# A change to a kernel

A Trainium2 kernel in raw Bass for eight cores. Each change is traced through the code before it is run; then its result is given, and at the end why.

## The inputs

From the reference program:

~~~python
kernel_name = 'mk_seq_preln_d1_jaxref_1024_9ae068'
~~~

The reference program's inputs, by name, type and shape, before any split over the cores:

~~~text
L0_attn_hidden_states: float32 [8, 4096, 1024]
L0_attn_W_qkv: float32 [1024, 4096]
L0_attn_W_g: float32 [1024, 2048]
L0_attn_W_proj: float32 [2048, 1024]
L0_attn_decay: float32 [8]
L0_ffn_ln_g: float32 [1024]
L0_ffn_ln_b: float32 [1024]
L0_ffn_bn_g: float32 [1024]
L0_ffn_bn_b: float32 [1024]
L0_ffn_bn_mean: float32 [1024]
L0_ffn_bn_var: float32 [1024]
L0_ffn_Wr: float32 [1024, 8]
L0_ffn_br: float32 [8]
L0_ffn_W_down: float32 [8, 1024, 64]
L0_ffn_b_down: float32 [8, 64]
L0_ffn_W_up: float32 [8, 64, 1024]
L0_ffn_b_up: float32 [8, 1024]
~~~

## The kernel

This version passes the check below. Parts that the changes do not touch are left out, as marked.

~~~python
import contextlib
import numpy as np
import ml_dtypes
import concourse.bass as bass
import concourse.mybir as mybir
from concourse.bass_utils import run_bass_kernel_spmd
F32 = mybir.dt.float32
BF16 = mybir.dt.bfloat16
I32 = mybir.dt.int32
AF = mybir.ActivationFunctionType
ALU = mybir.AluOpType
AX = mybir.AxisListType
T, D, HH = 4096, 1024, 8
NT = T // 128
KF = D // 128
# ... lines 16 to 22 stand in the diff
        if i < NT:
            order += [(nb, i) for nb in range(4)]
        if i >= 2:
            order += [("p0", i - 2), ("p1", i - 2)]
# ... lines 27 to 35 stand in the diff
    d_x = nc.dram_tensor("x", [NT, 128, D], F32, kind="ExternalInput").ap()
    d_w = nc.dram_tensor("wqkvg", [128, NB, KF, 512], F32, kind="ExternalInput").ap()
    d_wp = nc.dram_tensor("wproj", [128, 16, D], F32, kind="ExternalInput").ap()
    d_tabs = nc.dram_tensor("tabs", [NT, 2, 128, 1024], BF16, kind="ExternalInput").ap()
    d_ident = nc.dram_tensor("ident_d", [128, 128], BF16, kind="ExternalInput").ap()
# ... lines 41 to 47 stand in the diff
    w_sb = A("w_sb", [128, NB, KF, 512], BF16)
    wp_sb = A("wp_sb", [128, 16, D], BF16)
    x_sb = [A(f"x{i}", [128, D], F32) for i in range(4)]
    tabq = A("tabq", [128, 1024], BF16)
    tabk = A("tabk", [128, 1024], BF16)
    z_sb = A("z_sb", [128, D], BF16)
    zT = [A(f"zT{i}", [128, D], BF16) for i in range(2)]
# ... lines 55 to 58 left out
    qr = A("qr", [128, 1024], BF16)
    kr = [A(f"kr{i}", [128, 1024], BF16) for i in range(2)]
    qT = A("qT", [128, 1024], BF16)
    kT = A("kT", [128, 1024], BF16)
# ... lines 63 to 65 left out
    ao = aog[:, 0, :]
    ggT = aog[:, 1, :]
# ... lines 68 to 71 left out
    ident = A("ident", [128, 128], BF16)
    tri = A("tri", [128, 128], BF16)
    cst = A("cst", [128, C_N], F32)
# ... lines 75 to 92 left out
    a_t = A("a_t", [128, NT], F32)
    na_t = A("na_t", [128, NT], F32)
# ... lines 95 to 99 left out
    sm = A("sm", [128, 40], F32)
    idx = A("idx", [128, 2], I32)
    gb = A("gb", [64, 2], F32)
    xs2 = ([w_sb[:, t // 2, (t % 2) * 4:(t % 2) * 4 + 4, :].rearrange("p k n -> p (k n)").bitcast(F32)
            for t in range(24)]
           + [wp_sb[:, 2 * (t - 24):2 * (t - 24) + 2, :].rearrange("p k n -> p (k n)").bitcast(F32)
              for t in range(24, 28)]
           + [x_sb[t % 4][:] for t in range(28, 32)])
# ... lines 108 to 116 stand in the diff
    PA = [nc.alloc_psum_tensor(f"PA{i}", [128, 512], F32) for i in range(3)]
    PT = [nc.alloc_psum_tensor(f"PT{i}", [128, 1024], BF16) for i in range(2)]
    PS = nc.alloc_psum_tensor("PS", [128, 512], F32)
    PO = [nc.alloc_psum_tensor(f"PO{i}", [128, 512], F32) for i in range(2)]
    PY = [PA[0], PA[1], PO[0], PO[1]]
    names = ["cst", "ld", "pows", "cset", "mask", "bnr", "cab",
# ... lines 123 to 130 stand in the diff
             "h_mm", "relu", "y_mm", "y_add", "out_st"]
    names += [f"w_in{i}" for i in range(NB)] + [f"wp_in{i}" for i in range(4)]
    names += [f"x_in{i}" for i in range(4)] + [f"xp_out{i}" for i in range(4)]
    names += ["tabq_in", "tabk_in"] + [f"xq_in{t}" for t in range(28)]
    def a_free(n):
        if n < 3:
            return None
        nb, t = A_ORDER[n - 3]
# ... lines 139 to 144 stand in the diff
        S = {n: stack.enter_context(nc.semaphore(n)) for n in names}
        block = stack.enter_context(nc.Block())
        @block.sync
        def _(E):
            E.dma_start(out=x_sb[0][:], in_=d_x[0]).then_inc(S["x_in0"], 16)
            E.dma_start(out=cst[:], in_=d_cst).then_inc(S["cst"], 16)
            E.dma_start(out=ident[:], in_=d_ident).then_inc(S["cst"], 16)
            E.dma_start(out=tri[:], in_=d_tri).then_inc(S["cst"], 16)
# ... lines 153 to 163 left out
            def tr_z(t):
                E.wait_ge(S["z"], t + 1)
                if t >= 2:
                    E.wait_ge(S["a_mm"], A_SEQ[(11, t - 2)] + 1)
                E.dma_start_transpose(out=zT[t % 2][:].rearrange("p (k n) -> p k n", n=128), in_=z_sb[:]
                                      ).then_inc(S[f"zT{t % 2}"], 16)
            def tr_q(t):
                E.wait_ge(S["qr"], t + 1)
                if t > 0:
                    E.wait_ge(S["o_mm"], 4 * t)
                E.dma_start_transpose(out=qT[:].rearrange("p (k n) -> p k n", n=128), in_=qr[:]
                                      ).then_inc(S["qT"], 16)
            def tr_k(t):
                E.wait_ge(S["kr"], t + 1)
                if t > 0:
                    E.wait_ge(S["s_mm"], 2 * t)
                E.dma_start_transpose(out=kT[:].rearrange("p (k n) -> p k n", n=128), in_=kr[t % 2][:]
                                      ).then_inc(S["kT"], 16)
            def tr_g(t, h):
                E.wait_ge(S["gg"], 2 * t + h + 1)
                if t > 0 and h == 0:
# ... lines 185 to 198 stand in the diff
                if i >= 1:
                    tr_g(i - 1, 0)
                    tr_g(i - 1, 1)
                if i >= 2 and i + 2 < NT:
                    load_x(i + 2)
            for t in range(24):
# ... lines 205 to 212 stand in the diff
                E.dma_start(out=xs2[t], in_=d_xp[t]).then_inc(S[f"xq_in{t}"], 16)
            for t in range(NT):
                E.wait_ge(S["y_add"], 2 * t + 2)
                E.dma_start(out=d_out[t], in_=xs2[t]).then_inc(S["out_st"], 16)
            E.wait_ge(S["out_st"], 16 * NT)
        @block.gpsimd
        def _(E):
# ... lines 220 to 223 left out
            def load_wp(j):
                E.wait_ge(S[f"w_in{6 + j}"], 16)
                E.dma_start(out=wp_sb[:, 4 * j:4 * j + 4], in_=d_wp[:, 4 * j:4 * j + 4]
                            ).then_inc(S[f"wp_in{j}"], 16)
            def ln1(t):
                E.wait_ge(S["mv1"], t + 1)
                E.tensor_scalar(r1t[:], mv1[:, 1:2], EPS, None, ALU.add).then_inc(S["r1t"], 1)
# ... lines 231 to 234 left out
            def gn(t):
                E.wait_ge(S["gmv"], t + 1)
                E.tensor_tensor(gve[:], gmv[:, :, 1], e2[:], ALU.add).then_inc(S["gve"], 1)
# ... lines 238 to 241 left out
            def ln2(t):
                E.wait_ge(S["mv2"], t + 1)
                E.tensor_scalar(a2t[:], mv2[:, 1:2], 1.0 + EPS, EPS * EPS, ALU.mult, ALU.add
                                ).then_inc(S["a2t"], 1)
                E.wait_ge(S["a2t"], t + 1)
                E.tensor_tensor(a_t[:, t:t + 1], a2t[:], nhalf[:, 0:1], ALU.pow).then_inc(S["a2r"], 1)
                E.wait_ge(S["a2r"], t + 1)
                E.tensor_scalar(na_t[:, t:t + 1], mv2[:, 0:1], a_t[:, t:t + 1], -1.0, ALU.mult, ALU.mult
# ... lines 250 to 255 left out
            E.wait_ge(S["cst"], 48)
            E.tensor_scalar(ct[:], cst[:, C_BNV:C_BNV + 8], EPS, None, ALU.add).then_inc(S["cset"], 1)
# ... lines 258 to 260 left out
            E.tensor_scalar(e2[:], e2[:], EPS, None, ALU.mult).then_inc(S["cset"], 1)
            E.wait_ge(S["cset"], 3)
            for nb in range(6, NB):
# ... lines 264 to 271 left out
                if i >= 2:
                    ln2(i - 2)
            E.wait_ge(S["idx"], 1)
            E.indirect_dma_start(out=wd_f, out_offset=None, in_=d_wd,
# ... lines 276 to 282 stand in the diff
            def block_qkvg(t, nb):
                n = A_SEQ[(nb, t)]
# ... lines 285 to 291 stand in the diff
                for k in range(KF):
                    mm = E.matmul(PA[n % 3][:], zT[t % 2][:, k * 128:(k + 1) * 128], w_sb[:, nb, k, :],
                                  start=(k == 0), stop=(k == KF - 1))
# ... lines 295 to 301 stand in the diff
                    for j in range(4):
                        E.wait_ge(S[f"wp_in{j}"], 16)
                sem, val = a_free(n)
                E.wait_ge(S[sem], val)
                for vt in range(16):
# ... lines 307 to 324 stand in the diff
                    h = 4 * s + hh
                    mm = E.matmul(PS[:, hh * 128:(hh + 1) * 128], kT[:, h * 128:(h + 1) * 128],
                                  qT[:, h * 128:(h + 1) * 128], start=True, stop=True)
                mm.then_inc(S["s_mm"], 1)
            def outputs(t, p):
                E.wait_ge(S["sT"], 2 * t + p // 2 + 1)
                if p == 0:
                    E.wait_ge(S["a_ev"], NB * t + 8)
                if t > 0:
                    E.wait_ge(S["st"], 4 * t)
                if p >= 2:
                    E.wait_ge(S["ao"], 4 * t + p - 1)
                for hh in range(2):
# ... lines 338 to 340 left out
                    if t > 0:
                        mm = E.matmul(PO[p % 2][:, hh * 256:(hh + 1) * 256], qT[:, h * 128:(h + 1) * 128],
                                      U[:, h * 256:(h + 1) * 256], start=False, stop=True)
                mm.then_inc(S["o_mm"], 1)
            def state(t, p):
                if p < 2:
                    E.wait_ge(S["ao"], 4 * t + 3 + p)
                else:
                    E.wait_ge(S["st"], 4 * t + p - 1)
                for hh in range(2):
                    h = 2 * p + hh
                    mm = E.matmul(PO[p % 2][:, hh * 256:(hh + 1) * 256],
                                  kr[t % 2][:, h * 128:(h + 1) * 128],
# ... lines 354 to 359 stand in the diff
                    if i >= 1:
                        outputs(i - 1, nb)
                if i >= 2:
                    block_proj(i - 2, 0)
                    block_proj(i - 2, 1)
                for nb in range(4, 8):
                    block_qkvg(i, nb)
# ... lines 367 to 373 stand in the diff
                scores(i, 1)
            for p in range(4):
                outputs(NT - 1, p)
            block_proj(NT - 2, 0)
# ... lines 378 to 386 stand in the diff
            E.wait_ge(S["xadd"], 2 * NT)
            for k in range(KF):
# ... lines 389 to 403 stand in the diff
                mm = E.matmul(PA[2][0:64, 32:33], wd_f[:, k * 64:(k + 1) * 64],
                              cst[:, C_LNB + k:C_LNB + k + 1], start=(k == 0), stop=(k == KF - 1))
            mm.then_inc(S["b_mm"], 1)
            def h_mm(g):
                E.wait_ge(S["zt2"], 4 * g + 4)
# ... lines 409 to 413 left out
                for k in range(KF):
                    mm = E.matmul(PS[0:64, :], wd_bf[:, k * 64:(k + 1) * 64], zt2[g % 3][:, k, :],
                                  start=(k == 0), stop=(k == KF - 1))
                mm.then_inc(S["h_mm"], 1)
            def y_mm(t):
                g = t // 4
                if t % 4 == 0:
# ... lines 421 to 427 stand in the diff
                    m = 2 * t + n
# ... lines 429 to 435 stand in the diff
            for t in range(NT):
                if t % 4 == 0 and t > 0 and t // 4 + 1 < 8:
                    h_mm(t // 4 + 1)
                y_mm(t)
                if t + 12 < NT:
                    ty(t + 12)
        @block.vector
        def _(E):
# ... lines 444 to 449 left out
                E.wait_ge(S["bst"], t + 1)
                if t > 0:
                    E.wait_ge(S["r1"], t)
                E.bn_aggr(mv1[:], bst[:].rearrange("p a b -> p (a b)")).then_inc(S["mv1"], 1)
# ... lines 454 to 460 stand in the diff
                sv = src[:].rearrange("p (h two r) -> p h two r", two=2, r=64)
                c4 = tab[:, 0:512].rearrange("p (h r) -> p h r", r=64).unsqueeze(2).broadcast_to([128, 8, 2, 64])
                s4 = tab[:, 512:1024].rearrange("p (h r) -> p h r", r=64).unsqueeze(2).broadcast_to([128, 8, 2, 64])
                t1 = rt1[:].rearrange("p (h two r) -> p h two r", two=2, r=64)
                t2 = rt2[:].rearrange("p (h two r) -> p h two r", two=2, r=64)
                dv = dst[:].rearrange("p (h two r) -> p h two r", two=2, r=64)
                E.tensor_tensor(t1, sv, c4, ALU.mult)
                E.tensor_tensor(t2, sv, s4, ALU.mult).then_inc(S[half], 1)
                E.wait_ge(S[half], t + 1)
                E.tensor_tensor(dv[:, :, 0], t1[:, :, 0], t2[:, :, 1], ALU.subtract)
                E.tensor_tensor(dv[:, :, 1], t1[:, :, 1], t2[:, :, 0], ALU.add).then_inc(S[done], 1)
            def rotq(t):
                E.wait_ge(S["a_ev"], NB * t + 2)
# ... lines 474 to 480 stand in the diff
                E.wait_ge(S["tabk_in"], 16 * (t + 1))
# ... lines 482 to 488 stand in the diff
                if t > 0 and p == 0:
                    E.wait_ge(S["gmv"], t)
                E.bn_stats(gst[:, 2 * p, :], ao[:, p * 512:p * 512 + 256])
                E.bn_stats(gst[:, 2 * p + 1, :], ao[:, p * 512 + 256:p * 512 + 512]).then_inc(S["gst"], 1)
# ... lines 493 to 499 left out
            def gn_apply(t, half):
                E.wait_ge(S["grs"], t + 1)
                for h in range(4 * half, 4 * half + 4):
                    last = E.tensor_scalar(ao[:, h * 256:(h + 1) * 256], ao[:, h * 256:(h + 1) * 256],
                                           gmv[:, h, 0:1], grs[:, h:h + 1], ALU.subtract, ALU.mult)
                last.then_inc(S["gna"], 1)
            def gating(t, half):
                E.wait_ge(S["gna"], 2 * t + half + 1)
                E.wait_ge(S["a_ev"], NB * t + 12)
                s = slice(half * 1024, (half + 1) * 1024)
                E.tensor_tensor(ao[:, s], ao[:, s], gate[:, t % 2, s], ALU.mult).then_inc(S["gg"], 1)
            def x_add(t, h):
                n = A_SEQ[(f"p{h}", t)]
                s = slice(h * 512, (h + 1) * 512)
                E.wait_ge(S["a_mm"], n + 1)
                E.tensor_tensor(x_sb[t % 4][:, s], PA[n % 3][:], x_sb[t % 4][:, s], ALU.add
# ... lines 516 to 526 left out
            def z_sum(t):
# ... lines 528 to 532 left out
                E.scalar_tensor_tensor(zacc[:], x_sb[t % 4][:], a_t[:, t:t + 1], zacc[:],
                                       ALU.mult, ALU.add).then_inc(S["zacc"], 1)
            def state(t, p):
                E.wait_ge(S["kv_mm"], 4 * t + p + 1)
                if t > 0:
                    E.wait_ge(S["st"], 4 * (t - 1) + p + 1)
                for hh in range(2):
# ... lines 540 to 544 left out
                    else:
                        last = E.scalar_tensor_tensor(u, u, dc[:, h:h + 1], kv, ALU.mult, ALU.add)
                last.then_inc(S["st"], 1)
            def masked(t, s):
                E.wait_ge(S["s_mm"], 2 * t + s + 1)
                if t > 0:
                    E.wait_ge(S["o_mm"], 4 * (t - 1) + 2 * s + 2)
                E.tensor_tensor(sT[:, s * 512:(s + 1) * 512], PS[:], mask[:, s * 512:(s + 1) * 512],
                                ALU.mult).then_inc(S["sT"], 1)
# ... lines 554 to 557 left out
            E.wait_ge(S["cst"], 48)
            E.wait_ge(S["pows"], 4)
            for h in range(HH):
                E.tensor_scalar(mask[:, h * 128:(h + 1) * 128], tri[:], ndc[:, h:h + 1], None, ALU.mult
                                ).then_inc(S["mask"], 1)
            E.wait_ge(S["bnr"], 1)
            E.tensor_tensor(cA[:], cA[:], cst[:, C_BNG:C_BNG + 8], ALU.mult).then_inc(S["cab"], 1)
            E.tensor_sub(cB[:], cst[:, C_LNB:C_LNB + 8], cst[:, C_BNM:C_BNM + 8]).then_inc(S["cab"], 1)
            E.wait_ge(S["cab"], 2)
            E.tensor_tensor(cB[:], cB[:], cA[:], ALU.mult).then_inc(S["cab"], 1)
            E.tensor_tensor(cA[:], cA[:], cst[:, C_LNG:C_LNG + 8], ALU.mult).then_inc(S["cab"], 1)
            E.wait_ge(S["cab"], 4)
# ... lines 570 to 575 stand in the diff
                if 1 <= i <= NT:
                    gn_stats(i - 1, 0)
                    gn_stats(i - 1, 1)
                if i < NT:
# ... lines 580 to 582 left out
                    gn_stats(i - 1, 3)
                    gn_aggr(i - 1)
                if i < NT:
                    rotk(i)
# ... lines 587 to 592 stand in the diff
                    gating(NT - 1, 1)
                if i >= 2:
                    x_add(i - 2, 0)
                if 1 <= i < NT:
# ... lines 597 to 609 left out
                    state(i - 1, 2)
                    state(i - 1, 3)
                if i < NT:
                    masked(i, 0)
# ... lines 614 to 637 stand in the diff
            E.wait_ge(S["cab"], 5)
            E.scalar_tensor_tensor(zb[:], PA[2][:, 0:8], sm[:, 0:1], cA[:], ALU.add, ALU.mult
                                   ).then_inc(S["zb0"], 1)
            E.wait_ge(S["zb0"], 1)
            E.tensor_add(zb[:], zb[:], cB[:]).then_inc(S["zb"], 1)
            norm2(9)
            E.wait_ge(S["lg_mm"], 1)
            E.tensor_tensor(sm[:, 8:16], PA[2][:, 16:24], cst[:, C_BR:C_BR + 8], ALU.add
                            ).then_inc(S["lg"], 1)
            E.wait_ge(S["lg"], 1)
            E.reduce_max(sm[:, 1:2], sm[:, 8:16], AX.X).then_inc(S["mx"], 1)
            E.wait_ge(S["mx"], 1)
            E.tensor_scalar(sm[:, 2:3], sm[:, 1:2], -1.0, None, ALU.mult).then_inc(S["nmx"], 1)
            E.wait_ge(S["ex"], 1)
            E.tensor_scalar(sm[:, 24:32], sm[:, 16:24], 1.0, None, ALU.is_ge).then_inc(S["oh"], 1)
            E.wait_ge(S["oh"], 1)
            E.tensor_tensor(sm[:, 32:40], sm[:, 24:32], cst[:, C_EROW:C_EROW + 8], ALU.mult
                            ).then_inc(S["ohm"], 1)
            E.wait_ge(S["ohm"], 1)
# ... lines 657 to 663 stand in the diff
            E.reciprocal(sm[:, 5:6], sm[:, 4:5]).then_inc(S["gbc"], 1)
            norm2(11)
            E.wait_ge(S["wd_in"], 16)
            E.tensor_tensor(wd_bf.rearrange("p (k n) -> p k n", n=64),
                            wd_f.rearrange("p (k n) -> p k n", n=64),
                            cst[:, C_LNG:C_LNG + 8].unsqueeze(2).broadcast_to([128, 8, 64]), ALU.mult
                            ).then_inc(S["wd_bf"], 1)
            E.wait_ge(S["wu_in"], 16)
            E.wait_ge(S["b_mm"], 1)
            E.tensor_tensor(gb[:, 0:1], PA[2][0:64, 32:33], wu_f[0:64, 1024:1025], ALU.add
                            ).then_inc(S["bsum"], 1)
# ... lines 675 to 687 stand in the diff
                E.wait_ge(S["y_mm"], m + 1)
                if n == 0:
# ... lines 690 to 703 stand in the diff
                if nb < 4:
                    if t > 0 and nb % 2 == 0:
                        E.wait_ge(S["qr" if nb == 0 else "kr"], t)
                    dst = (qn if nb < 2 else kn)[:, (nb % 2) * 512:(nb % 2 + 1) * 512]
                    E.activation(dst, PA[n % 3][:], AF.Copy).then_inc(S["a_ev"], 1)
                elif nb < 8:
                    if t >= 2 and nb == 4:
                        E.wait_ge(S["kv_mm"], 4 * (t - 1))
                    h = 2 * (nb - 4)
                    E.activation(v_sb[:, t % 2, h * 256:(h + 1) * 256], PA[n % 3][:, 0:256], AF.Copy,
                                 scale=dneg[:, h:h + 1])
                    E.activation(v_sb[:, t % 2, (h + 1) * 256:(h + 2) * 256], PA[n % 3][:, 256:512],
                                 AF.Copy, scale=dneg[:, h + 1:h + 2]).then_inc(S["a_ev"], 1)
                else:
                    if t >= 2 and nb == 8:
                        E.wait_ge(S["gg"], 2 * (t - 1))
                    E.activation(gate[:, t % 2, (nb - 8) * 512:(nb - 7) * 512], PA[n % 3][:], AF.Silu
                                 ).then_inc(S["a_ev"], 1)
            def ev_o(t, p):
                E.wait_ge(S["o_mm"], 4 * t + p + 1)
                if t > 0 and p == 0:
                    E.wait_ge(S["ggT0"], 16 * t)
                    E.wait_ge(S["ggT1"], 16 * t)
                E.activation(ao[:, p * 512:(p + 1) * 512], PO[p % 2][:], AF.Copy).then_inc(S["ao"], 1)
            E.wait_ge(S["cst"], 48)
            E.activation(ld[:], cst[:, C_DEC:C_DEC + 8], AF.Ln).then_inc(S["ld"], 1)
            E.wait_ge(S["ld"], 1)
            E.activation(dneg[:], ld[:], AF.Exp, scale=cst[:, C_J:C_J + 1]).then_inc(S["pows"], 1)
            E.activation(e2[:], ld[:], AF.Exp, scale=cst[:, C_J2:C_J2 + 1]).then_inc(S["pows"], 1)
# ... lines 733 to 738 stand in the diff
                    if i >= 1:
# ... lines 740 to 747 stand in the diff
                if t < 28:
                    E.wait_ge(S[f"xq_in{t}"], 16)
                E.wait_ge(S["a2"], t + 1)
# ... lines 751 to 757 stand in the diff
            def ev_y(t):
                g = t // 4
                E.wait_ge(S["ty_mm"], t + 1)
                if t % 4 == 0:
                    if g == 0:
                        E.wait_ge(S["o_mm"], 4 * NT)
                        E.wait_ge(S["kv_mm"], 4 * (NT - 1))
                    elif g == 1:
                        E.wait_ge(S["gg"], 2 * NT)
                    elif g == 2:
                        E.wait_ge(S["a_mm"], A_SEQ[("p1", NT - 1)] + 1)
# ... lines 769 to 775 stand in the diff
                if g == 0:
                    E.wait_ge(S["gb"], 1)
                    E.wait_ge(S["o_mm"], 4 * NT)
                if g >= 2:
                    E.wait_ge(S["y_mm"], 8 * (g - 1))
# ... lines 781 to 812 stand in the diff
    return nc
def _host_constants():
    bf = ml_dtypes.bfloat16
    QK_DIM, SCALE_BASE = 1024, 512.0
    dim_half = QK_DIM // 2
    base_scale = ((np.arange(0, QK_DIM, 2) + 0.4 * QK_DIM) / (1.4 * QK_DIM)).astype(np.float64)
    pos = np.arange(T, dtype=np.float64)
    scale = (base_scale[None, :] ** (pos[:, None] / SCALE_BASE))
    inv_freq = 1.0 / 10000.0 ** (np.arange(dim_half) / dim_half)
    sinus = pos[:, None] * inv_freq[None, :]
    sin, cos = np.sin(sinus), np.cos(sinus)
    dkinv = (QK_DIM // HH) ** -0.5
    tabs = np.concatenate([cos * scale * dkinv, sin * scale * dkinv,
                           cos / scale, sin / scale], axis=1).astype(np.float32).astype(bf)
    ident = np.eye(128, dtype=np.float32).astype(bf)
    tri = np.triu(np.ones((128, 128), np.float32)).astype(bf)
    return tabs, ident, tri
_QKPERM = None
def _qk_perm():
    global _QKPERM
    if _QKPERM is None:
# ... lines 834 to 837 left out
        _QKPERM = np.asarray(perm)
    return _QKPERM
def _col8(v):
    return np.ascontiguousarray(np.asarray(v, np.float32).reshape(8, 128).T)
def kernel(L0_attn_hidden_states, L0_attn_W_qkv, L0_attn_W_g, L0_attn_W_proj,
           L0_attn_decay, L0_ffn_ln_g, L0_ffn_ln_b, L0_ffn_bn_g, L0_ffn_bn_b,
           L0_ffn_bn_mean, L0_ffn_bn_var, L0_ffn_Wr, L0_ffn_br, L0_ffn_W_down,
           L0_ffn_b_down, L0_ffn_W_up, L0_ffn_b_up):
    x = np.asarray(L0_attn_hidden_states, np.float32)
    Wqkv = np.asarray(L0_attn_W_qkv, np.float32)
    Wg = np.asarray(L0_attn_W_g, np.float32)
    Wproj = np.asarray(L0_attn_W_proj, np.float32)
    perm = _qk_perm()
    w = np.concatenate([Wqkv[:, 0:1024][:, perm], Wqkv[:, 1024:2048][:, perm], Wqkv[:, 2048:4096], Wg],
                       axis=1)
    wqkvg = np.ascontiguousarray(w.reshape(KF, 128, NB, 512).transpose(1, 2, 0, 3))
    wproj = np.ascontiguousarray(Wproj.reshape(16, 128, D).transpose(1, 0, 2))
    tabs, ident, tri = _host_constants()
    tabs = np.ascontiguousarray(tabs.reshape(NT, 128, 2, 1024).transpose(0, 2, 1, 3))
    Wr = np.asarray(L0_ffn_Wr, np.float32)
    p = np.arange(128, dtype=np.float32)
    cst = np.zeros((128, C_N), np.float32)
    cst[:, C_DEC:C_DEC + 8] = np.asarray(L0_attn_decay, np.float32).reshape(1, 8)
    cst[:, C_J] = -p
    cst[:, C_J2] = -2.0 * (p + 128.0)
    cst[:, C_LNG:C_LNG + 8] = _col8(L0_ffn_ln_g)
    cst[:, C_LNB:C_LNB + 8] = _col8(L0_ffn_ln_b)
    cst[:, C_BNM:C_BNM + 8] = _col8(L0_ffn_bn_mean)
    cst[:, C_BNV:C_BNV + 8] = _col8(L0_ffn_bn_var)
    cst[:, C_BNG:C_BNG + 8] = _col8(L0_ffn_bn_g)
    cst[:, C_BNB:C_BNB + 8] = _col8(L0_ffn_bn_b)
    cst[:, C_BR:C_BR + 8] = np.asarray(L0_ffn_br, np.float32).reshape(1, 8)
# ... lines 870 to 884 stand in the diff
        in_maps.append({
            "x": np.ascontiguousarray(x[b].reshape(NT, 128, D)), "wqkvg": wqkvg, "wproj": wproj,
            "tabs": tabs, "ident_d": ident, "tri_d": tri, "cst_d": cst, "wd_d": wd, "wu_d": wu,
        })
    res = run_bass_kernel_spmd(nc, in_maps, core_ids=list(range(8)))
    out = np.empty((8, T, D), np.float32)
    for b in range(8):
        out[b] = np.asarray(res.results[b]["out"], np.float32).reshape(T, D)
    return out
~~~

## The check

Each version is built for the chip and then run in the instruction-level simulator with its race detector on. The run must end, and the outputs must be finite and agree with the reference within bounds. A version can fail by a data race, a semaphore race, a deadlock, NaN or inf, wrong values, a read of memory that it has not written, or a refusal by the build. The simulator fills memory that was never written with NaN and refuses most reads of bytes that still belong to an earlier tile.

## Change 1, to the kernel above

~~~diff
--- before.py
+++ after.py
@@ -16,7 +16,7 @@
 NB = 12
 EPS = 1e-5
 C_DEC, C_J, C_J2, C_LNG, C_LNB, C_BNM, C_BNV, C_BNG, C_BNB = 0, 8, 9, 10, 18, 26, 34, 42, 50
-C_BR, C_WR, C_EROW, C_P128, C_P97, C_N = 58, 66, 130, 138, 139, 140
+C_BR, C_WR, C_EROW, C_P128, C_P66, C_M, C_N = 58, 66, 130, 138, 139, 140, 141
 def a_order():
     order = []
     for i in range(NT + 2):
@@ -27,9 +27,20 @@
         if i < NT:
             order += [(nb, i) for nb in range(4, NB)]
     return order
+PZ, PQK = 2, 1
+def t_order():
+    order = [("z", t) for t in range(PZ)]
+    for t in range(PQK):
+        order += [("q", t), ("k", t)]
+    order += [("y", t) for t in range(4)]
+    order += [("g0", NT - 1), ("g1", NT - 1)]
+    order += [("y", t) for t in range(4, NT)]
+    return order
 A_ORDER = a_order()
 A_SEQ = {what: n for n, what in enumerate(A_ORDER)}
-Z2_DVE = [t for t in range(4, NT) if t % 2]
+T_ORDER = t_order()
+T_SEQ = {what: n for n, what in enumerate(T_ORDER)}
+Z2_DVE = [5, 7, 9, 11] + [t for t in range(12, NT) if t % 2]
 Z2_ACT = [t for t in range(NT) if t not in Z2_DVE]
 def build_nc():
     nc = bass.Bass("TRN2", target_bir_lowering=False, dynamic_dma_scratch_size=8192)
@@ -41,7 +52,7 @@
     d_tri = nc.dram_tensor("tri_d", [128, 128], BF16, kind="ExternalInput").ap()
     d_cst = nc.dram_tensor("cst_d", [128, C_N], F32, kind="ExternalInput").ap()
     d_wd = nc.dram_tensor("wd_d", [8 * 128, 512], F32, kind="ExternalInput").ap()
-    d_wu = nc.dram_tensor("wu_d", [8 * 97, 1025], F32, kind="ExternalInput").ap()
+    d_wu = nc.dram_tensor("wu_d", [8 * 66, 1025], F32, kind="ExternalInput").ap()
     d_xp = nc.dram_tensor("xp", [NT, 128, D], F32, kind="Internal").ap()
     d_out = nc.dram_tensor("out", [NT, 128, D], F32, kind="ExternalOutput").ap()
     A = nc.alloc_sbuf_tensor
@@ -108,9 +119,9 @@
     z2 = [z_sb, qn, kn, rt1, rt2, qr]
     zt2 = [r[:].rearrange("p two n -> p (two n)").rearrange("p (k n) -> p k n", n=512)
            for r in (v_sb, gate, aog)]
-    hT = [qT[0:97, 0:512], qT[0:97, 512:1024]]
+    hT = [qT[0:66, 0:512], qT[0:66, 512:1024]]
     wd_f = wp_sb[:, 8, :].bitcast(F32)
-    wu_f = wp_sb[:, 9:12, :].rearrange("p k n -> p (k n)").bitcast(F32)[0:97, 0:1025]
+    wu_f = wp_sb[:, 9:12, :].rearrange("p k n -> p (k n)").bitcast(F32)[0:66, 0:1025]
     wd_bf = wp_sb[:, 12, 0:512]
     wu_bf = wp_sb[:, 13, :]
     bu_h = wp_sb[:, 14, :]
@@ -123,8 +134,8 @@
              "bst", "mv1", "r1t", "r1", "z", "rot1q", "qr", "rot1k", "kr",
              "gst", "gmv", "gve", "grs", "gna", "gg", "xadd", "b2t", "mv2", "a2t", "a2r", "a2",
              "zacc0", "zacc", "st", "sT",
-             "a_mm", "ty_mm", "s_mm", "o_mm", "kv_mm",
-             "a_ev", "zT0", "zT1", "qT", "kT", "ggT0", "ggT1", "ao",
+             "a_mm", "tz_mm", "tq_mm", "tk_mm", "tg_mm", "ty_mm", "s_mm", "o_mm", "kv_mm",
+             "a_ev", "zT0", "zT1", "qT", "kT", "zTe", "qTe", "kTe", "ggTe", "ggT0", "ggT1", "ao",
              "z2a", "z2d", "zt2", "nsum", "zs_mm", "c8", "zb0", "zb", "lg_mm", "lg", "mx", "nmx",
              "ex", "sum", "gbc", "oh", "ohm", "imax", "idx", "wd_in", "wu_in", "wd_bf", "wu_bf",
              "buh", "bum", "b_mm", "bsum", "gb", "hones",
@@ -139,6 +150,20 @@
         if nb in ("p0", "p1"):
             return "xadd", 2 * t + (nb == "p1") + 1
         return "a_ev", NB * t + nb + 1
+    def t_free(n):
+        if n < 2:
+            return None
+        kind, t = T_ORDER[n - 2]
+        return {"z": ("zTe", t + 1), "q": ("qTe", t + 1), "k": ("kTe", t + 1), "g0": ("ggTe", 1),
+                "g1": ("ggTe", 2), "y": ("zt2", t + 1)}[kind]
+    def zT_done(t):
+        if t < PZ:
+            return "zTe", t + 1
+        return f"zT{t % 2}", 16 * len(range(PZ + (t - PZ) % 2, t + 1, 2))
+    def qT_done(t):
+        return ("qTe", t + 1) if t < PQK else ("qT", 16 * (t - PQK + 1))
+    def kT_done(t):
+        return ("kTe", t + 1) if t < PQK else ("kT", 16 * (t - PQK + 1))
     def z2_done(t):
         return ("z2d", Z2_DVE.index(t) + 1) if t in Z2_DVE else ("z2a", Z2_ACT.index(t) + 1)
     with contextlib.ExitStack() as stack:
@@ -185,14 +210,20 @@
                     E.wait_ge(S["a_mm"], A_SEQ[("p1", t - 1)] + 1)
                 E.dma_start_transpose(out=ggT[:, h * 1024:(h + 1) * 1024].rearrange("p (k n) -> p k n", n=128),
                                       in_=ao[:, h * 1024:(h + 1) * 1024]).then_inc(S[f"ggT{h}"], 16)
-            tr_z(0)
             for i in range(NT):
-                tr_q(i)
+                if i >= PQK:
+                    tr_q(i)
+                else:
+                    E.wait_ge(S["qr"], i + 1)
                 if i + 1 < NT:
                     E.dma_start(out=tabq[:], in_=d_tabs[i + 1, 0]).then_inc(S["tabq_in"], 16)
-                tr_k(i)
+                if i >= PQK:
+                    tr_k(i)
+                else:
+                    E.wait_ge(S["kr"], i + 1)
                 if i + 1 < NT:
                     E.dma_start(out=tabk[:], in_=d_tabs[i + 1, 1]).then_inc(S["tabk_in"], 16)
+                if PZ <= i + 1 < NT:
                     tr_z(i + 1)
                 if i >= 2 and i - 2 < 28:
                     store_xp(i - 2)
@@ -205,8 +236,6 @@
                 E.wait_ge(S["a_mm"], A_SEQ[(t // 2, NT - 1)] + 1)
                 E.wait_ge(S[f"xp_out{t % 4}"], 16 * (t // 4 + 1))
                 E.dma_start(out=xs2[t], in_=d_xp[t]).then_inc(S[f"xq_in{t}"], 16)
-            tr_g(NT - 1, 0)
-            tr_g(NT - 1, 1)
             for t in range(24, 28):
                 E.wait_ge(S["a_mm"], A_SEQ[("p1", NT - 1)] + 1)
                 E.wait_ge(S[f"xp_out{t % 4}"], 16 * (t // 4 + 1))
@@ -276,7 +305,7 @@
                                  in_offset=bass.IndirectOffsetOnAxis(ap=idx[:, 0:1], axis=0)
                                  ).then_inc(S["wd_in"], 16)
             E.indirect_dma_start(out=wu_f, out_offset=None, in_=d_wu,
-                                 in_offset=bass.IndirectOffsetOnAxis(ap=idx[0:97, 1:2], axis=0)
+                                 in_offset=bass.IndirectOffsetOnAxis(ap=idx[0:66, 1:2], axis=0)
                                  ).then_inc(S["wu_in"], 16)
         @block.tensor
         def _(E):
@@ -285,7 +314,8 @@
                 if t == 0:
                     E.wait_ge(S[f"w_in{nb}"], 16)
                 if nb == 0:
-                    E.wait_ge(S[f"zT{t % 2}"], 16 * (t // 2 + 1))
+                    sem, val = zT_done(t)
+                    E.wait_ge(S[sem], val)
                 if a_free(n):
                     sem, val = a_free(n)
                     E.wait_ge(S[sem], val)
@@ -295,7 +325,9 @@
                 mm.then_inc(S["a_mm"], 1)
             def block_proj(t, h):
                 n = A_SEQ[(f"p{h}", t)]
-                if h == 0:
+                if h == 0 and t == NT - 1:
+                    E.wait_ge(S["ggTe"], 2)
+                elif h == 0:
                     E.wait_ge(S["ggT0"], 16 * (t + 1))
                     E.wait_ge(S["ggT1"], 16 * (t + 1))
                 if t == 0 and h == 0:
@@ -307,18 +339,36 @@
                     mm = E.matmul(PA[n % 3][:], ggT[:, vt * 128:(vt + 1) * 128],
                                   wp_sb[:, vt, h * 512:(h + 1) * 512], start=(vt == 0), stop=(vt == 15))
                 mm.then_inc(S["a_mm"], 1)
+            def transposes(kind, t, src, done):
+                n = T_SEQ[(kind, t)]
+                if t_free(n):
+                    sem, val = t_free(n)
+                    E.wait_ge(S[sem], val)
+                for k in range(8):
+                    tr = E.transpose(PT[n % 2][:, k * 128:(k + 1) * 128], src[:, k * 128:(k + 1) * 128],
+                                     ident[:])
+                tr.then_inc(S[done], 1)
+            def tz(t):
+                E.wait_ge(S["z"], t + 1)
+                transposes("z", t, z_sb, "tz_mm")
+            def tq(t):
+                E.wait_ge(S["qr"], t + 1)
+                transposes("q", t, qr, "tq_mm")
+            def tk(t):
+                E.wait_ge(S["kr"], t + 1)
+                transposes("k", t, kr[t % 2], "tk_mm")
+            def tg(t, h):
+                E.wait_ge(S["gg"], 2 * t + h + 1)
+                transposes(f"g{h}", t, ao[:, h * 1024:(h + 1) * 1024], "tg_mm")
             def ty(t):
                 sem, val = z2_done(t)
                 E.wait_ge(S[sem], val)
-                if t >= 2:
-                    E.wait_ge(S["zt2"], t - 1)
-                for k in range(8):
-                    tr = E.transpose(PT[t % 2][:, k * 128:(k + 1) * 128],
-                                     z2[t % 6][:, k * 128:(k + 1) * 128], ident[:])
-                tr.then_inc(S["ty_mm"], 1)
+                transposes("y", t, z2[t % 6], "ty_mm")
             def scores(t, s):
-                E.wait_ge(S["qT"], 16 * (t + 1))
-                E.wait_ge(S["kT"], 16 * (t + 1))
+                sem, val = qT_done(t)
+                E.wait_ge(S[sem], val)
+                sem, val = kT_done(t)
+                E.wait_ge(S[sem], val)
                 if t + s > 0:
                     E.wait_ge(S["sT"], 2 * t + s)
                 for hh in range(4):
@@ -354,6 +404,8 @@
                                   v_sb[:, t % 2, h * 256:(h + 1) * 256], start=True, stop=True)
                 mm.then_inc(S["kv_mm"], 1)
             E.wait_ge(S["cst"], 48)
+            for t in range(PZ):
+                tz(t)
             for i in range(NT):
                 for nb in range(4):
                     block_qkvg(i, nb)
@@ -367,7 +419,11 @@
                     if i >= 1:
                         state(i - 1, nb - 4)
                 block_qkvg(i, 8)
+                if i < PQK:
+                    tq(i)
                 block_qkvg(i, 9)
+                if i < PQK:
+                    tk(i)
                 block_qkvg(i, 10)
                 scores(i, 0)
                 block_qkvg(i, 11)
@@ -378,9 +434,11 @@
             block_proj(NT - 2, 1)
             for t in range(4):
                 ty(t)
+            tg(NT - 1, 0)
+            tg(NT - 1, 1)
             block_proj(NT - 1, 0)
             block_proj(NT - 1, 1)
-            for t in range(4, 8):
+            for t in range(4, 6):
                 ty(t)
             E.wait_ge(S["zacc"], NT)
             E.wait_ge(S["nsum"], 1)
@@ -389,15 +447,14 @@
                 E.matmul(PA[2][:, k:k + 1], zacc[:, k * 128:(k + 1) * 128], ones[:, 0:1],
                          start=True, stop=True)
             E.matmul(PA[2][:, 8:9], ones[:], nsum[:, 0:1], start=True, stop=True).then_inc(S["zs_mm"], 1)
-            ty(8)
+            ty(6)
             E.wait_ge(S["zb"], 1)
             for k in range(KF):
                 mm = E.matmul(PA[2][:, 16:24], zb[:, k:k + 1].broadcast_to([128, 128]),
                               cst[:, C_WR + k * 8:C_WR + (k + 1) * 8], start=(k == 0), stop=(k == KF - 1))
             mm.then_inc(S["lg_mm"], 1)
-            ty(9)
-            ty(10)
-            ty(11)
+            for t in range(7, 12):
+                ty(t)
             E.wait_ge(S["wd_in"], 16)
             E.wait_ge(S["lg"], 1)
             for k in range(KF):
@@ -421,7 +478,8 @@
                     E.wait_ge(S["relu"], g + 1)
                 if t == 0:
                     E.wait_ge(S["bum"], 1)
-                    E.wait_ge(S["hones"], 2)
+                    E.wait_ge(S["wu_bf"], 1)
+                    E.wait_ge(S["hones"], 1)
                     E.wait_ge(S["ao"], 4 * NT)
                     E.wait_ge(S["st"], 4 * (NT - 1))
                 for n in range(2):
@@ -429,7 +487,7 @@
                     if m >= 4:
                         E.wait_ge(S["y_add"], m - 3)
                     E.matmul(PY[m % 4][:], hT[g % 2][:, (t % 4) * 128:(t % 4 + 1) * 128],
-                             wu_bf[0:97, n * 512:(n + 1) * 512], start=True, stop=True
+                             wu_bf[0:66, n * 512:(n + 1) * 512], start=True, stop=True
                              ).then_inc(S["y_mm"], 1)
             h_mm(0)
             h_mm(1)
@@ -454,7 +512,8 @@
             def ln1_apply(t):
                 E.wait_ge(S["r1"], t + 1)
                 if t > 0:
-                    E.wait_ge(S[f"zT{(t - 1) % 2}"], 16 * ((t - 1) // 2 + 1))
+                    sem, val = ("tz_mm", t) if t - 1 < PZ else zT_done(t - 1)
+                    E.wait_ge(S[sem], val)
                 E.tensor_scalar(z_sb[:], x_sb[t % 4][:], mv1[:, 0:1], r1[:, 0:1], ALU.subtract, ALU.mult
                                 ).then_inc(S["z"], 1)
             def rot(t, src, tab, dst, half, done):
@@ -474,7 +533,8 @@
                 E.wait_ge(S["tabq_in"], 16 * (t + 1))
                 if t > 0:
                     E.wait_ge(S["kr"], t)
-                    E.wait_ge(S["qT"], 16 * t)
+                    sem, val = ("tq_mm", t) if t - 1 < PQK else qT_done(t - 1)
+                    E.wait_ge(S[sem], val)
                 rot(t, qn, tabq, qr, "rot1q", "qr")
             def rotk(t):
                 E.wait_ge(S["a_ev"], NB * t + 4)
@@ -482,7 +542,8 @@
                 E.wait_ge(S["qr"], t + 1)
                 if t >= 2:
                     E.wait_ge(S["kv_mm"], 4 * (t - 1))
-                    E.wait_ge(S["kT"], 16 * (t - 1))
+                    sem, val = ("tk_mm", t - 1) if t - 2 < PQK else kT_done(t - 2)
+                    E.wait_ge(S[sem], val)
                 rot(t, kn, tabk, kr[t % 2], "rot1k", "kr")
             def gn_stats(t, p):
                 E.wait_ge(S["ao"], 4 * t + p + 1)
@@ -570,6 +631,16 @@
             E.tensor_add(cB[:], cB[:], cst[:, C_BNB:C_BNB + 8])
             E.tensor_scalar(cA[:], cA[:], 1.0 / T, None, ALU.mult).then_inc(S["cab"], 1)
             E.wait_ge(S["mask"], 8)
+            def norm2(t):
+                if t < 28:
+                    E.wait_ge(S[f"xq_in{t}"], 16)
+                if t >= 6:
+                    E.wait_ge(S["ty_mm"], t - 5)
+                else:
+                    sem, val = qT_done(NT - 1)
+                    E.wait_ge(S[sem], val)
+                E.tensor_scalar(z2[t % 6][:], xs2[t], a_t[:, t:t + 1], na_t[:, t:t + 1],
+                                ALU.mult, ALU.add).then_inc(S["z2d"], 1)
             def iteration(i):
                 if i + 1 < NT:
                     ln1_stats(i + 1)
@@ -587,6 +658,7 @@
                 if i + 1 < NT:
                     ln1_apply(i + 1)
                 if i == NT:
+                    norm2(5)
                     gn_apply(NT - 1, 0)
                     gating(NT - 1, 0)
                     gn_apply(NT - 1, 1)
@@ -614,24 +686,11 @@
                     masked(i, 1)
             for i in range(NT + 2):
                 iteration(i)
-            def norm2(t):
-                if t < 28:
-                    E.wait_ge(S[f"xq_in{t}"], 16)
-                if t >= 6:
-                    E.wait_ge(S["ty_mm"], t - 5)
-                else:
-                    E.wait_ge(S["qT"], 16 * NT)
-                E.tensor_scalar(z2[t % 6][:], xs2[t], a_t[:, t:t + 1], na_t[:, t:t + 1],
-                                ALU.mult, ALU.add).then_inc(S["z2d"], 1)
             E.wait_ge(S["a2"], NT)
             E.reduce_sum(nsum[:, 0:1], na_t[:], AX.X).then_inc(S["nsum"], 1)
-            norm2(5)
             norm2(7)
             E.wait_ge(S["o_mm"], 4 * NT)
-            E.memset(qT[64:97, :], 0.0).then_inc(S["hones"], 1)
-            E.wait_ge(S["hones"], 1)
-            E.memset(qT[64:65, :], 1.0)
-            E.memset(qT[96:97, :], 1.0).then_inc(S["hones"], 1)
+            E.memset(qT[64:66, :], 1.0).then_inc(S["hones"], 1)
             E.wait_ge(S["zs_mm"], 1)
             E.tensor_copy(sm[:, 0:1], PA[2][:, 8:9]).then_inc(S["c8"], 1)
             E.wait_ge(S["c8"], 1)
@@ -657,7 +716,7 @@
             E.reduce_max(sm[:, 3:4], sm[:, 32:40], AX.X).then_inc(S["imax"], 1)
             E.wait_ge(S["imax"], 1)
             E.tensor_scalar(idx[:, 0:1], sm[:, 3:4], -128.0, cst[:, C_P128:C_P128 + 1], ALU.mult, ALU.add)
-            E.tensor_scalar(idx[:, 1:2], sm[:, 3:4], -97.0, cst[:, C_P97:C_P97 + 1], ALU.mult, ALU.add
+            E.tensor_scalar(idx[:, 1:2], sm[:, 3:4], -66.0, cst[:, C_P66:C_P66 + 1], ALU.mult, ALU.add
                             ).then_inc(S["idx"], 1)
             E.reduce_sum(sm[:, 4:5], sm[:, 16:24], AX.X).then_inc(S["sum"], 1)
             E.wait_ge(S["sum"], 1)
@@ -675,13 +734,11 @@
             E.wait_ge(S["bsum"], 1)
             E.wait_ge(S["gbc"], 1)
             E.tensor_scalar(gb[:, 1:2], gb[:, 0:1], sm[0:64, 5:6], None, ALU.mult).then_inc(S["gb"], 1)
-            E.wait_ge(S["wu_bf"], 1)
-            E.tensor_scalar(bu_h[96:97, :], wu_f[96:97, 0:1024], sm[96:97, 5:6], None, ALU.mult
-                            ).then_inc(S["buh"], 1)
-            E.tensor_scalar(wu_bf[64:65, :], wu_f[64:65, 0:1024], sm[64:65, 5:6], None, ALU.mult)
+            E.tensor_scalar(bu_h[64:66, :], wu_f[64:66, 0:1024], sm[64:66, 5:6], cst[64:66, C_M:C_M + 1],
+                            ALU.mult, ALU.mult).then_inc(S["buh"], 1)
             E.wait_ge(S["buh"], 1)
-            E.scalar_tensor_tensor(wu_bf[96:97, :], wu_f[96:97, 0:1024], sm[96:97, 5:6], bu_h[96:97, :],
-                                   ALU.mult, ALU.subtract).then_inc(S["bum"], 1)
+            E.scalar_tensor_tensor(wu_bf[64:66, :], wu_f[64:66, 0:1024], sm[64:66, 5:6], bu_h[64:66, :],
+                                   ALU.mult, ALU.add).then_inc(S["bum"], 1)
             def y_add(t, n):
                 m = 2 * t + n
                 s = slice(n * 512, (n + 1) * 512)
@@ -690,14 +747,30 @@
                     sem, val = z2_done(t)
                     E.wait_ge(S[sem], val)
                 E.tensor_tensor(xs2[t][:, s], PY[m % 4][:], xs2[t][:, s], ALU.add).then_inc(S["y_add"], 1)
-            for g in range(8):
-                for t in range(4 * g, 4 * g + 4):
-                    y_add(t, 0)
-                    y_add(t, 1)
-                    if t + 12 in Z2_DVE:
-                        norm2(t + 12)
+            norm2(13)
+            norm2(15)
+            for t in range(NT):
+                y_add(t, 0)
+                y_add(t, 1)
+                if t + 16 in Z2_DVE:
+                    norm2(t + 16)
         @block.scalar
         def _(E):
+            def ev_zT(t):
+                E.wait_ge(S["tz_mm"], t + 1)
+                E.activation(zT[t % 2][:], PT[T_SEQ[("z", t)] % 2][:], AF.Copy).then_inc(S["zTe"], 1)
+            def ev_qT(t):
+                E.wait_ge(S["tq_mm"], t + 1)
+                E.activation(qT[:], PT[T_SEQ[("q", t)] % 2][:], AF.Copy).then_inc(S["qTe"], 1)
+            def ev_kT(t):
+                E.wait_ge(S["tk_mm"], t + 1)
+                E.activation(kT[:], PT[T_SEQ[("k", t)] % 2][:], AF.Copy).then_inc(S["kTe"], 1)
+            def ev_g(h):
+                E.wait_ge(S["tg_mm"], h + 1)
+                if h == 0:
+                    E.wait_ge(S["a_mm"], A_SEQ[("p1", NT - 2)] + 1)
+                E.activation(ggT[:, h * 1024:(h + 1) * 1024], PT[T_SEQ[(f"g{h}", NT - 1)] % 2][:], AF.Copy
+                             ).then_inc(S["ggTe"], 1)
             def ev_block(t, nb):
                 n = A_SEQ[(nb, t)]
                 E.wait_ge(S["a_mm"], n + 1)
@@ -733,6 +806,8 @@
             E.activation(dc[:], ld[:], AF.Exp, scale=128.0).then_inc(S["pows"], 1)
             E.activation(ndc[:], ld[:], AF.Exp, scale=-128.0).then_inc(S["pows"], 1)
             E.wait_ge(S["pows"], 4)
+            for t in range(PZ):
+                ev_zT(t)
             for i in range(NT):
                 for nb in range(4):
                     ev_block(i, nb)
@@ -740,8 +815,14 @@
                         ev_o(i - 1, nb)
                 for nb in range(4, 8):
                     ev_block(i, nb)
-                for nb in range(8, NB):
-                    ev_block(i, nb)
+                ev_block(i, 8)
+                if i < PQK:
+                    ev_qT(i)
+                ev_block(i, 9)
+                if i < PQK:
+                    ev_kT(i)
+                ev_block(i, 10)
+                ev_block(i, 11)
             for p in range(4):
                 ev_o(NT - 1, p)
             def norm2(t):
@@ -751,7 +832,8 @@
                 if t >= 6:
                     E.wait_ge(S["ty_mm"], t - 5)
                 elif t == 0:
-                    E.wait_ge(S[f"zT{(NT - 1) % 2}"], 16 * (NT // 2))
+                    sem, val = zT_done(NT - 1)
+                    E.wait_ge(S[sem], val)
                     E.wait_ge(S["kr"], NT)
                 E.activation(z2[t % 6][:], xs2[t], AF.Identity, scale=a_t[:, t:t + 1],
                              bias=na_t[:, t:t + 1]).then_inc(S["z2a"], 1)
@@ -769,7 +851,7 @@
                     else:
                         E.wait_ge(S["h_mm"], g - 2)
                 E.activation(zt2[g % 3][:, :, (t % 4) * 128:(t % 4 + 1) * 128],
-                             PT[t % 2][:].rearrange("p (k n) -> p k n", n=128), AF.Copy
+                             PT[T_SEQ[("y", t)] % 2][:].rearrange("p (k n) -> p k n", n=128), AF.Copy
                              ).then_inc(S["zt2"], 1)
             def relu(g):
                 E.wait_ge(S["h_mm"], g + 1)
@@ -781,32 +863,36 @@
                 E.activation(hT[g % 2][0:64, :], PS[0:64, :], AF.Relu, bias=gb[:, 1:2],
                              scale=sm[0:64, 5:6]).then_inc(S["relu"], 1)
             E.activation(ld[:, 0:1], dc[:, 0:1], AF.Exp)
-            for t in range(3):
+            for t in range(4):
                 norm2(t)
-            ev_y(0)
-            norm2(3)
-            for t in range(1, 4):
+            for t in range(4):
                 ev_y(t)
+            ev_g(0)
+            ev_g(1)
             norm2(4)
             norm2(6)
-            for t in range(4, 8):
-                ev_y(t)
             norm2(8)
-            ev_y(8)
+            ev_y(4)
             norm2(10)
+            ev_y(5)
+            ev_y(6)
             E.wait_ge(S["nmx"], 1)
             E.activation(sm[:, 16:24], sm[:, 8:16], AF.Exp, bias=sm[:, 2:3]).then_inc(S["ex"], 1)
+            ev_y(7)
+            ev_y(8)
             for t in range(9, 12):
                 ev_y(t)
             E.wait_ge(S["wu_in"], 16)
-            E.activation(wu_bf[0:97, :], wu_f[:, 0:1024], AF.Copy).then_inc(S["wu_bf"], 1)
+            E.activation(wu_bf[0:64, :], wu_f[0:64, 0:1024], AF.Copy).then_inc(S["wu_bf"], 1)
             relu(0)
+            norm2(12)
+            norm2(14)
             relu(1)
             for t in range(12, NT):
                 if t % 4 == 0 and t > 12:
                     relu(t // 4 - 2)
-                if t in Z2_ACT:
-                    norm2(t)
+                if t + 4 in Z2_ACT:
+                    norm2(t + 4)
                 ev_y(t)
             relu(6)
             relu(7)
@@ -870,15 +956,15 @@
     cst[:, C_WR:C_WR + 64] = Wr.reshape(8, 128, 8).transpose(1, 0, 2).reshape(128, 64)
     cst[:, C_EROW:C_EROW + 8] = 8.0 - np.arange(8, dtype=np.float32)
     cst[:, C_P128] = 8 * 128 + p
-    cst[:, C_P97] = 8 * 97 + p
+    cst[:, C_P66] = 8 * 66 + p
     Wd = np.asarray(L0_ffn_W_down, np.float32)
     wd = np.ascontiguousarray(Wd.reshape(8, 8, 128, 64).transpose(0, 2, 1, 3).reshape(1024, 512))
-    wu = np.zeros((8, 97, 1025), np.float32)
+    wu = np.zeros((8, 66, 1025), np.float32)
     wu[:, 0:64, 0:1024] = np.asarray(L0_ffn_W_up, np.float32)
-    wu[:, 64, 0:1024] = np.asarray(L0_ffn_b_up, np.float32)
-    wu[:, 96, 0:1024] = np.asarray(L0_ffn_b_up, np.float32)
+    wu[:, 64:66, 0:1024] = np.asarray(L0_ffn_b_up, np.float32)[:, None, :]
+    cst[65, C_M] = -1.0
     wu[:, 0:64, 1024] = np.asarray(L0_ffn_b_down, np.float32)
-    wu = np.ascontiguousarray(wu.reshape(8 * 97, 1025))
+    wu = np.ascontiguousarray(wu.reshape(8 * 66, 1025))
     nc = build_nc()
     in_maps = []
     for b in range(8):
~~~

### Trace

1. Hunks in order.
- Constants: C_P97 becomes C_P66, and C_M is added (C_N = 141).
- `PZ, PQK = 2, 1`, `t_order`, `T_SEQ`, and a new Z2_DVE list.
- d_wu, wu_f and hT go from 97 rows to 66.
- Semaphores: tz_mm, tq_mm, tk_mm, tg_mm, zTe, qTe, kTe, ggTe are added.
- `t_free`, `zT_done`, `qT_done`, `kT_done` are added.
- Sync: `tr_z(0)` is dropped, `tr_q`/`tr_k` for i < 1 become waits, `tr_z(i + 1)` runs only from 2, and the tr_g pair for NT-1 is dropped.
- gpsimd: the gather uses 66 indices.
- PE: `transposes`, tz, tq, tk, tg on PT[n % 2]; tz(0) and tz(1) go before the main loop; tq(0) and tk(0) go inside i = 0; tg goes before the last projection; the ty calls are regrouped.
- Vector: waits in ln1_apply, rotq and rotk; norm2 is moved up with norm2(5) at i == NT; one memset of qT[64:66]; bias rows 64:66; y_add interleave.
- Scalar: ev_zT, ev_qT, ev_kT, ev_g; regrouped tail.
- Host: wu has 66 rows, and cst[65, C_M] = -1.

2. PT rotation. T_ORDER gives z0 = 0, z1 = 1, q0 = 2, k0 = 3, y0..y3 = 4..7, g0 = 8, g1 = 9, y4 = 10, y5 = 11, y6 = 12. Through `t_free`, q0 waits zTe >= 1, k0 waits zTe >= 2, y0 waits qTe >= 1, y1 waits kTe >= 1, g0 waits zt2 >= 3, g1 waits zt2 >= 4, y4 waits ggTe >= 1, y5 waits ggTe >= 2, and y6 waits zt2 >= 5. Each value names the evacuation of the tile two places earlier, and PE issues in this order. PT reuse closes on `E.wait_ge(S[sem], val)`.

3. Semaphore counts of the remaining DMA transposes. zT_done(2) = 16 * len(range(2, 3, 2)) = 16 on zT0. zT_done(3) = 16 * len(range(3, 4, 2)) = 16 on zT1. zT_done(31) = 16 * len(range(3, 32, 2)) = 16 * 15 = 240, and tr_z(3), 5, ..., 31 is 15 transfers. qT_done(1) = 16, and qT_done(31) = 496 from 31 transfers. These agree.

4. Start of the PE stream. After `E.wait_ge(S["cst"], 48)` comes `for t in range(PZ): tz(t)`, so tz(0) and then tz(1), ahead of `block_qkvg(0, 0)`. tz(t) begins `E.wait_ge(S["z"], t + 1)`: tz(0) needs z >= 1, tz(1) needs z >= 2. Question: can z reach 2 before any projection of row block 0 has run?

5. The writer of z is ln1_apply, `E.tensor_scalar(z_sb[:], ...).then_inc(S["z"], 1)`, on the vector engine. The in-iteration call is `if i + 1 < NT: ln1_apply(i + 1)`, so z's second increment comes from iteration(0). The call for t = 0 falls in lines left out. ln1_apply(1) itself waits r1 >= 2 and tz_mm >= 1; tz(0) supplies the latter, so its own waits are satisfiable.

6. What stands ahead of it on the vector queue in iteration(0)? ln1_stats(1) comes first and the gn_stats part is skipped. The order of the printed lines is then
`if i < NT: rotk(i)` (lines 585-586), followed directly by the hunk at old line 587, `if i + 1 < NT: ln1_apply(i + 1)`.
So rotk(0) precedes ln1_apply(1). rotk(0) opens with `E.wait_ge(S["a_ev"], NB * t + 4)`, a_ev >= 4, and then `E.wait_ge(S["qr"], t + 1)`, where qr comes from rotq(0), which waits a_ev >= 2. The engine's own stream is in program order, so z stays at 1 until a_ev is 4.

7. Who raises a_ev? Only scalar's ev_block(0, nb), in `for i in range(NT)`. Ahead of that loop scalar now runs `for t in range(PZ): ev_zT(t)`. ev_zT(1) waits `S["tz_mm"], 2`, which is given by tz(1). Behind it, ev_block(0, 0) waits a_mm >= 1, given by block_qkvg(0, 0), which sits behind tz(1) on PE.

8. The cycle is: PE's tz(1) waits z >= 2; vector's ln1_apply(1) is behind rotk(0), which waits a_ev >= 4; ev_block(0, 0..3) needs both tz_mm >= 2 (scalar is stopped in ev_zT(1)) and a_mm >= 1 (PE is stopped in tz(1)). Neither route supplies it. Sync and gpsimd give no z: sync's first loop step now waits `S["qr"], 1`, also after rotq(0), and gpsimd's ln1 produces r1t and r1 only.

9. Could an unseen call break it? The four lines 554-557 before the vector setup have room for the prologue of block 0. A call of ln1_apply(1) there would make iteration(0) apply block 1 a second time and shift every later `z` count, while in the passing version tr_z(t) waited exactly `S["z"], t + 1`, one increment per block. Lines 580-582 sit after `if i < NT:` and before gn_stats(i - 1, 3), and the same count argument covers them. The diff moves no ln1_apply call. The passing version had no cycle because tr_z(1) came after tr_k(0) on sync, and PE asked for zT1 only at block_qkvg(1, 0).

10. Does anything fail before the stall? tz(0) writes PT[0] from z_sb after z >= 1, with ident covered by cst >= 48. ev_zT(0) reads PT[0] after tz_mm >= 1. ln1_apply(1), the next writer of z_sb, never runs. The operands are bf16 transposes of 128 x 128 into a bf16 PSUM tile with even unit-step runs, a form the Trainium skill's PSUM page describes as landing each element at its own address. No race or unwritten read precedes.

11. Remaining places, briefly. hT rows 64:66 are set to 1.0; wu_bf row 64 gets hi + 0 and row 65 gets v - hi, since bu_h is b * s * C_M with C_M 0 at partition 64 and -1 at 65. Row 64 becomes v + 0 and row 65 becomes v - bf16(v), so the sum is 2v - bf16(v), close to v only if the two rows combine so; bu_h[64] = 0 gives wu_bf[64] = bf16(v), and bu_h[65] = -bf16(v) gives the residual. Their sum is v, so the split is correct.

12. Tail. y4 and y5 wait on ggTe; tg(31, h) waits gg up to 64; norm2(5) at i == NT waits xq_in5, which sync issues after its main loop without depending on gating. norm2(10) on scalar needs ty_mm >= 5, and ty(4) precedes it on PE. No second cycle appears.

13. Weighing. The one fault found is the wait cycle at start-up, met on every schedule because it follows from program order on PE, vector and scalar alone. Forecast: the version stops with PE in tz(1), scalar in ev_zT(1) and vector in the first rotary step, a deadlock.

Verdict before the run: it deadlocks (chance of passing: 4 in 100).

### Result

The version deadlocked.

~~~text
DeadlockException: Deadlock detected!
simulate(): machine quiescent with 5 timeline(s) still parked — deadlock:
  Core 0: DVE waits for ACT, ACT waits for PE, PE waits for DVE.
  Core 0: DVE is stuck at I-8381 (EventSemaphore, just before kernel.py:526): a_ev (Sem141) is 0 and must be >= 2. ACT I-11915 (Activation, kernel.py:781) would add 1, but comes 3 instructions after I-11912, where ACT is stuck; 383 more instructions would add to it.
  Core 0: ACT is stuck at I-11912 (EventSemaphore, just before kernel.py:761): tz_mm (Sem133) is 1 and must be >= 2. PE I-1410 (Matmult, kernel.py:348) would add 1, but comes 8 instructions after I-1402, where PE is stuck.
  Core 0: PE is stuck at I-1402 (EventSemaphore, just before kernel.py:348): z (Sem111) is 1 and must be >= 2. DVE I-8398 (TensorScalarPtr, kernel.py:517) would add 1, but comes 17 instructions after I-8381, where DVE is stuck; 30 more instructions would add to it.
  Core 0: SP is stuck at I-55 (EventSemaphore, just before kernel.py:219): qr (Sem113) is 0 and must be >= 1. DVE I-8387 (TensorTensor, kernel.py:530) would add 1, but comes 6 instructions after I-8381, where DVE is stuck; 31 more instructions would add to it.
  Core 0: PL is stuck at I-884 (EventSemaphore, just before kernel.py:259): mv1 (Sem108) is 2 and must be >= 3. DVE I-8409 (BNStatsAggregate, kernel.py:511) would add 1, but comes 28 instructions after I-8381, where DVE is stuck; 29 more instructions would add to it.
~~~

## Trying a fix

Step 8 of the trace already found this cycle: PE stands in tz(1) with z at 1 of 2, ACT in ev_zT(1) with tz_mm at 1 of 2, and DVE with a_ev at 0 of 2, in rotq(0) rather than rotk(0).

~~~diff
--- before.py
+++ after.py
@@ -405,6 +405,5 @@
                 mm.then_inc(S["kv_mm"], 1)
             E.wait_ge(S["cst"], 48)
-            for t in range(PZ):
-                tz(t)
+            tz(0)
             for i in range(NT):
                 for nb in range(4):
@@ -420,4 +419,6 @@
                         state(i - 1, nb - 4)
                 block_qkvg(i, 8)
+                if i + 1 < PZ:
+                    tz(i + 1)
                 if i < PQK:
                     tq(i)
@@ -807,6 +808,5 @@
             E.activation(ndc[:], ld[:], AF.Exp, scale=-128.0).then_inc(S["pows"], 1)
             E.wait_ge(S["pows"], 4)
-            for t in range(PZ):
-                ev_zT(t)
+            ev_zT(0)
             for i in range(NT):
                 for nb in range(4):
@@ -817,4 +817,6 @@
                     ev_block(i, nb)
                 ev_block(i, 8)
+                if i + 1 < PZ:
+                    ev_zT(i + 1)
                 if i < PQK:
                     ev_qT(i)
~~~

Blocks 0 to 8 of row block 0 now precede tz(1), so a_ev can reach 4 and rotk(0) and ln1_apply(1) can run. The order z0, z1, q0, k0 and every count stay as T_ORDER has them, and ev_zT(1) still precedes block_qkvg(1, 0). The risk is a fault in the regrouped tail or in left-out lines that the stall hid; the printed waits of the tail were followed and close. Chance of passing: 86 in 100.

The patched version passed the check.

The run confirms that the wait cycle is gone in the simulator; the patched version was not run on a chip. The patch cures it, and gives up only `tz(1)` and `ev_zT(1)` ahead of the main loop. Just before block 8 would serve too. `t_order` was left alone, so its order matches the calls at `PZ` = 2 but not at 3, where z2 would be issued after k0.

## Why change 1 failed

Each engine takes its stream in order, so a hoisted wait must not need a count that only instructions behind it, on its own or another parked stream, can bring about. The rule comes from the code. Before the change, `tr_z(i + 1)` on sync followed `tr_k(i)`, and PE first needed its result at row block i + 1. A chip would hang too: the Trainium skill's page on debugging hangs lists unsatisfiable semaphore waits as a cause.

The trace in hindsight. Steps 4 to 8 decided it, and the message prints the same ring.

Step 11, "the sum is 2v - bf16(v)": false and withdrawn within the step; row 64 holds bf16(v), row 65 bf16(v - bf16(v)), so the sum is v up to rounding. Step 12, "without depending on gating": false; sync's loop calls tr_g up to tile 30, which waits gg up to 62. Only tile 31's gating is not needed.

Steps 5, 8 and 9 leaned on left-out lines; the printed z = 1 and mv1 = 2 fit them. The pass of the patched version, whose edits leave the tail alone, settles step 12's no-cycle claim in the simulator.

To carry over. When work moves from one queue into the streams of other engines, check for each moved wait whether the producer of its count sits behind a wait that, directly or through further engines, only later instructions of those streams can satisfy.
